# A change to a kernel

A Trainium2 kernel in raw Bass. Each change is traced through the code before it is run; then its result is given, and at the end why.

## The inputs

From the reference program:

~~~python
kernel_name = 'mk_lm_tower_d1_tok_ids512_r4_189e75'
~~~

The reference program's inputs, by name, type and shape:

~~~text
x: int32 [128, 128]
L0_tok_weight: float32 [12500, 128]
L0_tok_num_value: int32 [12500]
L0_tok_is_num: bool [12500]
L0_attn_Wq: float32 [128, 512]
L0_attn_Wkv: float32 [128, 1024]
L0_attn_scale: float32 [8]
L0_attn_mix_pre: float32 [8, 8]
L0_attn_mix_post: float32 [8, 8]
L0_attn_Wout: float32 [512, 128]
L0_attn_bout: float32 [128]
L0_ffn_Wr_sp: float32 [128, 8]
L0_ffn_br_sp: float32 [8]
L0_ffn_Wr_fq: float32 [128, 8]
L0_ffn_br_fq: float32 [8]
L0_ffn_Ws1: float32 [128, 512]
L0_ffn_bs1: float32 [512]
L0_ffn_Ws2: float32 [512, 128]
L0_ffn_bs2: float32 [128]
L0_ffn_W1_sp: float32 [8, 128, 512]
L0_ffn_b1_sp: float32 [8, 512]
L0_ffn_W2_sp: float32 [8, 512, 128]
L0_ffn_b2_sp: float32 [8, 128]
L0_ffn_W1_fq: float32 [8, 128, 512]
L0_ffn_b1_fq: float32 [8, 512]
L0_ffn_W2_fq: float32 [8, 512, 128]
L0_ffn_b2_fq: float32 [8, 128]
~~~

## The kernel

This version passes the check below. Parts that the changes do not touch are left out, as marked.

~~~python
from contextlib import ExitStack
import concourse.bass as bass
from concourse import mybir
F32 = mybir.dt.float32
F32R = mybir.dt.float32r
BF16 = mybir.dt.bfloat16
I32 = mybir.dt.int32
U8 = mybir.dt.uint8
ALU = mybir.AluOpType
ACT = mybir.ActivationFunctionType
X_AXIS = mybir.AxisListType.X
P = 128
VOCAB, D = 12500, 128
B, N = 128, 128
TILES = B * N // P
H, DH = 8, 64
HD = H * DH
HC = HD // P
E, FF = 8, 512
FC = FF // P
CAP = 1280
ROWS = E * CAP
BANKS = 2
RE = BANKS * E
# ... lines 25 to 31 left out
HEAD = 8
# ... lines 33 to 38 stand in the diff
BATCH = 8
LATE = TILES - 2 * BATCH
VR = VOCAB // P
REST = VOCAB - VR * P
VS = VR + 1
VC = 8
CHUNKS = -(-VS // VC)
def need(eng, sem, count, most=None):
    if isinstance(count, int):
        if most is not None:
            count = min(count, most)
        if count <= 0:
            return
    eng.wait_ge(sem, count)
def need_apart(eng, sem, count):
    need(eng, sem, count)
    if not isinstance(count, int):
        eng.nop(nofuse=True)
class Chain:
    def __init__(self, eng, sem):
        self.eng, self.sem, self.n, self.at = eng, sem, 0, None
    def inc(self, ins):
        self.n += 1
        ins.then_inc(self.sem, 1)
# ... lines 63 to 74 left out
        self.at = (i, first, per, self.n)
    def leave(self, rounds):
        _, _, per, before = self.at
        assert self.n - before == per, (self.n - before, per)
        self.n = before + per * rounds
        self.at = None
def pipelined(eng, step, body, first, last, lead, end, chain=None, per=0):
    for t in range(-lead, first * body):
        step(0, t)
    with eng.Fori(first, last) as i:
        if chain:
            chain.enter(i, first, per)
        for k in range(body):
            step(i, k)
        if chain:
            chain.leave(last - first)
    for t in range(last * body, end):
        step(0, t)
def build(nc, x, weight, num_value, is_num, Wq, Wkv, scale, mix_pre, mix_post, Wout, bout,
# ... lines 94 to 101 stand in the diff
        ident = keep("ident", [P, P])
        h_sb = keep("h_sb", [P, TILES * D])
# ... lines 104 to 117 stand in the diff
                    for n in ("M_hi", "M_lo", "N_hi", "N_lo")}
# ... lines 119 to 133 stand in the diff
        self.wr, self.br_b, self.bout_b = sb("wr", [P, RE]), sb("br_b", [P, RE]), sb("bout_b", [P, D])
        self.tri = sb("tri", [P, P], BF16)
        self.ones = sb("ones", [P, P], BF16)
        self.rank, self.rank_i = sb("rank", [P, E]), sb("rank_i", [P, E], I32)
        self.chosen = sb("chosen", [P, (BATCH + 1) * RE], BF16)
# ... lines 139 to 144 stand in the diff
        self.w1_hi, self.w1_lo = sb(f"w1_hi{k}", [P, FF], F32R), sb(f"w1_lo{k}", [P, FF], F32R)
        self.b1_c, self.b2_b = sb(f"b1_{k}", [P, FC]), sb(f"b2_{k}", [P, D])
def load_expert(sp, weights, e, slot, sem):
    W1, b1, W2, b2 = weights
    if len(W1.shape) == 3:
        W1, b1, W2, b2 = (t[bass.ds(e, 1)] for t in weights)
        src = (W1.rearrange("o d f -> (o d) f"), b1.rearrange("o (c p) -> p (o c)", p=P),
               W2.rearrange("o (c p) d -> p (o c) d", p=P), b2.to_broadcast([P, D]))
    else:
        src = (W1, b1.rearrange("(c p) -> p c", p=P), W2.rearrange("(c p) d -> p c d", p=P),
               b2.rearrange("(o d) -> o d", o=1).to_broadcast([P, D]))
    for dst, one in zip((slot.w1[:, :], slot.b1_c[:, :], slot.w2[:, :, :], slot.b2_b[:, :]), src):
        sp.dma_start(dst, one, allow_slow_non_contiguous=True).then_inc(sem, 16)
def split_expert(nc, dve, slot, s_hi, s_lo, count):
    nc.vector.tensor_copy(slot.w1_hi[:, :], slot.w1[:, :]).then_inc(s_hi, 1)
# ... lines 160 to 166 stand in the diff
        return VC if c < CHUNKS - 1 else VS - VC * (CHUNKS - 1)
    def cols(c):
        return slice(c * CH, c * CH + rows_of(c) * D)
    with ExitStack() as s:
        def sb(name, shape, dt=F32):
            return s.enter_context(nc.sbuf_tensor(name, shape, dt))
        def pb(name, width):
            return s.enter_context(nc.psum_tensor(name, [P, width], F32))
        def sem(name):
            return s.enter_context(nc.semaphore(name))
# ... lines 177 to 180 left out
        part = sb("part", [P, 4, VS])
# ... lines 182 to 209 left out
        S = {n: sem("s_" + n) for n in names}
# ... lines 211 to 213 left out
        block = s.enter_context(nc.Block())
# ... lines 215 to 217 left out
        def _(pool):
# ... lines 219 to 256 left out
            for c in range(CHUNKS):
# ... lines 258 to 265 left out
                if c == 0:
# ... lines 267 to 270 left out
                    link.inc(nc.gpsimd.iota(C.rank_i[:, :], [[-1, E]], base=E, channel_multiplier=0))
                    made["rank_i"] = link.n
                if c == 1:
# ... lines 274 to 280 stand in the diff
            sp.dma_start(isn[:, 0:VR], is_num[0:P * VR].rearrange("(p r) -> p r", p=P)).then_inc(S["num"], 16)
# ... lines 282 to 284 left out
            sp.dma_start(h_sb[:, cols(0)], w_main[:, cols(0)]).then_inc(s_row[0], 16)
            for dst, src in ((wq[:, :], Wq), (wkv[:, :], Wkv),
# ... lines 287 to 289 left out
                sp.dma_start(dst, src, allow_slow_non_contiguous=True).then_inc(S["weights"], 16)
# ... lines 291 to 421 left out
        def _(dve):
# ... lines 423 to 476 left out
            dve.wait_ge(S["hi"], 1)
            link.inc(nc.vector.tensor_tensor(mats["M_lo"][:, :], ps_m[:, :], mats["M_hi"][:, :].bitcast(F32), ALU.subtract))
            for half, src in enumerate((ps_t, ps_c)):
                at = slice(half * 512, (half + 1) * 512)
                dve.wait_ge(S["hi"], 2 + half)
                link.inc(nc.vector.tensor_tensor(mats["N_lo"][:, at], src[:, :], mats["N_hi"][:, at].bitcast(F32), ALU.subtract))
            link.wait()
def send(nc, sent, x2, to_row, t, b, sem):
# ... lines 485 to 493 stand in the diff
    with ExitStack() as s:
        def sb(name, shape, dt=F32):
            return s.enter_context(nc.sbuf_tensor(name, shape, dt))
        def pb(name, cols):
            return s.enter_context(nc.psum_tensor(name, [P, cols], F32))
        def sem(name):
            return s.enter_context(nc.semaphore(name))
# ... lines 501 to 504 left out
        xT_hi = sb("xT_hi", [P, 4, 2 * N], F32R)
        xT_lo = sb("xT_lo", [P, 4, 2 * N], F32R)
        w_hi = [sb(f"w_hi{k}", [P, 2, H, N], F32R) for k in range(2)]
        w_lo = [sb(f"w_lo{k}", [P, 2, H, N], F32R) for k in range(2)]
# ... lines 509 to 527 left out
        slot = sb("slot", [P, BATCH * BANKS])
# ... lines 529 to 532 left out
        ps_x = pb("ps_x", 512)
        ps_o = pb("ps_o", 512)
# ... lines 535 to 542 left out
        S = {n: sem("a_" + n) for n in names}
        s_got = [sem(f"a_got{k}") for k in range(8)]
        s_sent = [sem(f"a_sent{k}") for k in range(8)]
        block = s.enter_context(nc.Block())
        def live(i, k):
            return not isinstance(i, int) or 0 <= BODY * i + k < TILES
        def tile(i, k):
            return i * BODY + k
        def group(i, k):
            return i * (BODY // 2) + k // 2
# ... lines 553 to 563 left out
        def _(sp):
            load_expert(sp, bank, 0, first, first.loaded)
            W1, b1, W2, _ = shared
            for dst, src in ((ws1[:, :], W1), (ws2[:, :, :], W2.rearrange("(c p) d -> p c d", p=P)),
                             (bs1_c[:, :], b1.rearrange("(c p) -> p c", p=P))):
                sp.dma_start(dst, src, allow_slow_non_contiguous=True).then_inc(S["head_w"], 16)
            for b in range(BANKS):
# ... lines 571 to 577 stand in the diff
            def step(i, k):
                j = k % 4
                if live(i, k - 2):
                    need(pool, S["rtot"], tile(i, k - 1))
                    need(pool, S["turned"], tile(i, k - 3))
                    nc.gpsimd.tensor_tensor(prob[k % 2][:, :].rearrange("p (g j) -> p g j", g=H),
                                            expd[k % 2][:, :].rearrange("p (g j) -> p g j", g=H),
                                            rtotal[k % 2][:, :].unsqueeze(2).to_broadcast([P, H, N]),
                                            ALU.mult).then_inc(S["normed"], 1)
# ... lines 587 to 628 left out
        def _(pe):
            def step(i, k):
# ... lines 631 to 697 left out
                if live(i, k - 3):
# ... lines 699 to 702 left out
                    for n, (lhs, rhs) in enumerate(((hi, "N_hi"), (hi, "N_lo"), (lo, "N_hi"))):
                        for half in range(2):
                            mm = nc.tensor.matmul(ps_ut[:, half * 512:(half + 1) * 512], lhs,
                                                  mats[rhs][:, half * 512:(half + 1) * 512], start=(n == 0), stop=(n == 2))
                    mm.then_inc(S["u_made"], 1)
                if j == 2 and live(i, k - 10):
# ... lines 709 to 715 stand in the diff
                        pe.wait_ge(S["head_made"], n + 1)
# ... lines 717 to 721 left out
                        mm.then_inc(S["head_turned"], 1)
# ... lines 723 to 768 left out
                    need(act, S["turned"], tile(i, k - 2))
# ... lines 770 to 775 left out
                        need(act, S["scored"], tile(i, 2 * m) - 2)
# ... lines 777 to 805 left out
        def _(dve):
# ... lines 807 to 811 left out
            def step(i, k):
# ... lines 813 to 830 left out
                    need(dve, S["scored"], tile(i, k + 1))
# ... lines 832 to 841 left out
                if live(i, 2 * (k // 2 + 1)):
                    m = k // 2 + 1
                    for q in (2 * (k % 2), 2 * (k % 2) + 1):
                        need(dve, S["w_hi"], group(i, 2 * m) * 4 + q + 1)
                        dst, hi = (w[m % 2][:, :, 2 * q:2 * q + 2, :].rearrange("p b g j -> p g b j") for w in (w_lo, w_hi))
                        nc.vector.tensor_tensor(dst, ps_w[q % 2][:, :].rearrange("p (g b j) -> p g b j", g=2, b=2),
                                                hi.bitcast(F32), ALU.subtract).then_inc(S["w_lo"], 1)
                next(route, None)
                if j in (1, 2) and live(i, k - 8 - (j == 1)):
# ... lines 851 to 854 left out
                    for b in range(2):
# ... lines 856 to 865 stand in the diff
                        link.inc(nc.vector.tensor_copy(n2[:, :, 1], rstd[a][:, 4:8]))
# ... lines 867 to 897 left out
                    nc.vector.tensor_tensor(xT_lo[:, c, :], ps_x[:, 0:2 * N], xT_hi[:, c, :].bitcast(F32), ALU.subtract).then_inc(S["xlo"], 1)
# ... lines 899 to 938 left out
            def router(i, k):
# ... lines 940 to 971 left out
                if at == 3:
# ... lines 973 to 983 left out
                    link.inc(nc.vector.tensor_copy(slots[:, bass.ds(c, BATCH * BANKS)], slot[:, :]))
# ... lines 985 to 1109 stand in the diff
                        nc.tensor.matmul(ps_h[c][:, f, :], hi, xT_hi[c][:, :], start=True, stop=False)
                        nc.tensor.matmul(ps_h[c][:, f, :], lo, xT_hi[c][:, :], start=False, stop=False)
                        mm = nc.tensor.matmul(ps_h[c][:, f, :], hi, xT_lo[c][:, :], start=False, stop=True)
                    mm.then_inc(S["up"], 1)
                if live(i, k - 1):
                    c, w = (k - 1) % 2, side(k - 1)
                    need(pe, S["gelu"], group(i, k))
                    need(pe, S["out"], group(i, k) - 2)
                    for b in range(2):
                        for f in range(FC):
# ... lines 1120 to 1125 stand in the diff
            def step(i, k):
                if live(i, k + 1):
                    c = (k + 1) % 2
                    need(act, S["turned"], group(i, k) + 2)
                    need(act, S["up"], group(i, k))
                    nc.scalar.activation(xT_hi[c][:, :], ps_x[c][:, 0:G], ACT.Copy).then_inc(S["xhi"], 1)
                if live(i, k):
                    c = k % 2
# ... lines 1134 to 1155 stand in the diff
                if live(i, k + 1):
# ... lines 1157 to 1240 stand in the diff
        "L0_ffn_b1_sp", "L0_ffn_W2_sp", "L0_ffn_b2_sp", "L0_ffn_W1_fq", "L0_ffn_b1_fq", "L0_ffn_W2_fq", "L0_ffn_b2_fq"]
# ... lines 1242 to 1255 left out
~~~

## The check

Each version is built for the chip and then run in the instruction-level simulator with its race detector on. The run must end, and the outputs must be finite and agree with the reference within bounds. A version can fail by a data race, a semaphore race, a deadlock, NaN or inf, wrong values, a read of memory that it has not written, or a refusal by the build. The simulator fills memory that was never written with NaN and refuses most reads of bytes that still belong to an earlier tile. The race detector takes semaphore waits and drains, with what follows from them, as order. Queue order serves between TensorE's matmuls and transposes, except in the row-tile case below; on another engine it does not order a compute instruction's write after an earlier compute instruction's read, whatever the distance. It also counts as data races, when nothing orders them, two engines on one PSUM bank and 32-partition quadrant, reads included; two matmuls from different row tiles of one tiling mode into one bank and quadrant; and two Pool instructions in which different Q7 cores both read or both write the same 16 partitions, the cores being counted from each operand's start partition. A wait on an engine's compute instruction covers its earlier compute instructions. Most reads of SBUF or PSUM bytes last written under another tensor's name are refused, padding included.

## Change 1, to the kernel above

~~~diff
--- before.py
+++ after.py
@@ -33,6 +33,9 @@
 ZERO_ROWS = 10
 FILLS = ROWS // P // ZERO_ROWS
 DROPPED = 1 << 20
+WIDE = D + 4
+CLEAR_ROWS = 8
+CLEARS = B * N // P // CLEAR_ROWS
 GROUP = 2 * P
 EACH = CAP // GROUP
 RING = EACH
@@ -94,8 +97,8 @@
           Wr_sp, br_sp, Wr_fq, br_fq, Ws1, bs1, Ws2, bs2,
           W1_sp, b1_sp, W2_sp, b2_sp, W1_fq, b1_fq, W2_fq, b2_fq, out):
     table = nc.dram_tensor("table", (VOCAB, D), F32).ap()
-    sent = [nc.dram_tensor(f"sent_{b}", (ROWS, D), F32).ap() for b in ("sp", "fq")]
-    answered = [nc.dram_tensor(f"answered_{b}", (ROWS, D), F32).ap() for b in ("sp", "fq")]
+    sent = [nc.dram_tensor(f"sent_{b}", (ROWS, WIDE), F32).ap() for b in ("sp", "fq")]
+    answers = [nc.dram_tensor(f"answers_{b}", (B * N, D), F32).ap() for b in ("sp", "fq")]
     with ExitStack() as whole:
         def keep(name, shape, dt=F32):
             return whole.enter_context(nc.sbuf_tensor(name, shape, dt))
@@ -104,14 +107,16 @@
         ids = keep("ids", [P, B], I32)
         slots = keep("slots", [P, TILES * BANKS], I32)
         gates = keep("gates", [P, TILES * BANKS])
-        x2 = [keep(f"x2_{k}", [P, D]) for k in range(16)]
+        x2 = keep("x2", [P, 16, WIDE])
         to_row = [keep(f"to_row{k}", [P, BATCH * BANKS], I32) for k in range(2)]
         norm2 = keep("norm2", [P, TILES * 2])
+        s_scattered = [whole.enter_context(nc.semaphore(f"scattered{k}")) for k in range(RING)]
+        s_cleared = whole.enter_context(nc.semaphore("s_cleared"))
         banks = ((W1_sp, b1_sp, W2_sp, b2_sp), (W1_fq, b1_fq, W2_fq, b2_fq), (Ws1, bs1, Ws2, bs2))
         first = ExpertSlot(keep, 0)
         first.loaded, first.s_hi, first.s_lo = (whole.enter_context(nc.semaphore(n)) for n in ("w_loaded", "w_hi", "w_lo"))
         with ExitStack() as s:
-            zeros = s.enter_context(nc.sbuf_tensor("zeros", [P, ZERO_ROWS * D], F32))
+            zeros = s.enter_context(nc.sbuf_tensor("zeros", [P, ZERO_ROWS, WIDE], F32))
             s_zeroed = s.enter_context(nc.semaphore("s_zeroed"))
             C = RouterConstants(lambda n, shape, dt=F32: s.enter_context(nc.sbuf_tensor(n, shape, dt)))
             mats = {n: s.enter_context(nc.sbuf_tensor(n, [P, H * D], F32R))
@@ -119,15 +124,13 @@
             masked = [s.enter_context(nc.sbuf_tensor(f"masked{k}", [P, H * N], F32)) for k in range(2)]
             off_diag = s.enter_context(nc.sbuf_tensor("off_diag", [P, N], I32))
             setup(nc, x, weight, num_value, is_num, Wq, Wkv, scale, mix_pre, mix_post, Wout,
-                  bout, Wr_sp, br_sp, Wr_fq, br_fq, table, sent, ident, ids, mats, masked, off_diag, h_sb, zeros, C)
+                  bout, Wr_sp, br_sp, Wr_fq, br_fq, table, sent, ident, ids, mats, masked, off_diag, h_sb, zeros, C, x2)
             attention(nc, banks[0], banks[2], first, C, table, sent, ident, h_sb, ids, slots,
-                      gates, norm2, x2, to_row, mats, masked, off_diag, zeros, s_zeroed)
-        acc = keep("acc", [P, TILES * D])
-        rows = [keep(f"rows{k}", [P, 2, D]) for k in range(RING)]
-        s_in = [whole.enter_context(nc.semaphore(f"in{k}")) for k in range(RING)]
-        for which in range(3):
-            feed_forward(nc, which, banks, first, bs2, sent, x2, to_row, answered, ident, h_sb, slots, gates, norm2, acc,
-                         rows, s_in, out.rearrange("b n d -> (b n) d"))
+                      gates, norm2, x2, to_row, mats, masked, off_diag, zeros, s_zeroed, answers, s_cleared)
+        res = [keep(f"res{k}", [P, 2, D]) for k in range(RING)]
+        tokens = [keep(f"tokens{k}", [P, 2], I32) for k in range(RING)]
+        experts(nc, banks, first, sent, x2, to_row, answers, ident, res, tokens, s_scattered, s_cleared)
+        shared_ffn(nc, first, answers, ident, h_sb, gates, norm2, res, s_scattered, out.rearrange("b n d -> (b n) d"))
 class RouterConstants:
     def __init__(self, sb):
         self.power, self.var = sb("power", [P, 8]), sb("var", [P, 8])
@@ -139,6 +142,7 @@
         self.carry = sb("carry", [P, RE])
         self.mv1 = [sb(f"mv1_{k}", [P, 4, 2]) for k in range(2)]
         self.mv2 = [sb(f"mv2_{k}", [P, 4, 2]) for k in range(2)]
+        self.token_i, self.token = sb("token_i", [P, TILES], I32), sb("token", [P, TILES])
 class ExpertSlot:
     def __init__(self, sb, k):
         self.w1, self.w2 = sb(f"w1_{k}", [P, FF]), sb(f"w2_{k}", [P, FC, D])
@@ -160,7 +164,7 @@
     dve.wait_ge(s_hi, count)
     nc.vector.tensor_tensor(slot.w1_lo[:, :], slot.w1[:, :], slot.w1_hi[:, :].bitcast(F32), ALU.subtract).then_inc(s_lo, 1)
 def setup(nc, x, weight, num_value, is_num, Wq, Wkv, scale, mix_pre, mix_post, Wout,
-          bout, Wr_sp, br_sp, Wr_fq, br_fq, table, sent, ident, ids, mats, masked, off_diag, h_sb, zeros, C):
+          bout, Wr_sp, br_sp, Wr_fq, br_fq, table, sent, ident, ids, mats, masked, off_diag, h_sb, zeros, C, x2):
     CH = VC * D
     KR = 2 * VC
     def rows_of(c):
@@ -274,7 +278,11 @@
                     link.wait()
                     link.inc(nc.gpsimd.affine_select(out=C.tri[:, :], in_=C.tri[:, :], compare_op=ALU.is_ge, fill=0.0,
                                                      base=0, pattern=[[1, P]], channel_multiplier=-1))
-            link(nc.gpsimd.memset(zeros[:, :], 0.0))
+            link.inc(nc.gpsimd.memset(x2[:, :, D:WIDE], 0.0))
+            link.inc(nc.gpsimd.iota(C.token_i[:, :], [[P, TILES]], base=0, channel_multiplier=1))
+            link(nc.gpsimd.memset(zeros[:, :, :], 0.0))
+            link.inc(nc.gpsimd.tensor_copy(C.token[:, :], C.token_i[:, :]))
+            link(nc.gpsimd.memset(zeros[:, :, D], float(DROPPED)))
         @block.sync
         def _(sp):
             sp.dma_start(num_i[:, 0:VR], num_value[0:P * VR].rearrange("(p r) -> p r", p=P)).then_inc(S["num"], 16)
@@ -485,9 +493,9 @@
     c = (t % BATCH) * BANKS + b
     nc.gpsimd.indirect_dma_start(
         sent[b], bass.IndirectOffsetOnAxis(ap=to_row[(t // BATCH) % 2][:, c:c + 1], axis=0),
-        x2[t % 16][:, :], None, bounds_check=ROWS - 1, oob_is_err=False).then_inc(sem, 16)
+        x2[:, t % 16, :], None, bounds_check=ROWS - 1, oob_is_err=False).then_inc(sem, 16)
 def attention(nc, bank, shared, first, C, table, sent, ident, h_sb, ids, slots, gates, norm2,
-              x2, to_row, mats, masked, off_diag, zeros, s_zeroed):
+              x2, to_row, mats, masked, off_diag, zeros, s_zeroed, answers, s_cleared):
     BODY, FIRST, LAST, LEAD, END = 16, 2, 7, 12, TILES + 20
     GROUPS, QUADS = TILES // 2, TILES // 4
     LOGIT_COL, CUM_COL = D, D + BATCH * RE
@@ -571,7 +579,12 @@
                 z_t = sent[b].rearrange("(p n r) d -> n p (r d)", p=P, r=ZERO_ROWS)
                 for n in range(FILLS):
                     sp.wait_ge(S["scored"], b * FILLS + n + 1)
-                    sp.dma_start(z_t[n], zeros[:, :]).then_inc(s_zeroed, 16)
+                    sp.dma_start(z_t[n], zeros[:, :, :].rearrange("p r d -> p (r d)")).then_inc(s_zeroed, 16)
+            for b in range(BANKS):
+                a_t = answers[b].rearrange("(p n r) d -> n p r d", p=P, r=CLEAR_ROWS)
+                for n in range(CLEARS):
+                    sp.wait_ge(S["scored"], BANKS * FILLS + 2 * (b * CLEARS + n + 1))
+                    sp.dma_start(a_t[n], zeros[:, 0:CLEAR_ROWS, 0:D]).then_inc(s_cleared, 16)
         @block.gpsimd
         def _(pool):
             link = Chain(pool, S["pchain"])
@@ -709,7 +722,7 @@
                     need(pe, S["x2"], group(i, k - 10) + 2)
                     need(pe, S["xlo"], group(i, k + 2) + 1, GROUPS)
                     for b in range(4):
-                        mm = nc.tensor.transpose(ps_x[:, b * N:(b + 1) * N], x2[(k - 10 + b) % 16][:, :], ident[:, :])
+                        mm = nc.tensor.transpose(ps_x[:, b * N:(b + 1) * N], x2[:, (k - 10 + b) % 16, 0:D], ident[:, :])
                     mm.then_inc(S["x2_turned"], 1)
                 for n in head_stages(i, k):
                     if n < HEAD:
@@ -856,10 +869,12 @@
                         t = t0 + b
                         a = ((t // 4) % 2, t % 4)
                         mean, rs = mv2[a[0]][:, a[1], 0:1], rstd[a[0]][:, 4 + a[1]:5 + a[1]]
-                        ins = nc.vector.tensor_scalar(x2[t % 16][:, :], h_sb[:, bass.ds(tile(i, t) * D, D)], mean, rs,
+                        ins = nc.vector.tensor_scalar(x2[:, t % 16, 0:D], h_sb[:, bass.ds(tile(i, t) * D, D)], mean, rs,
                                                       ALU.subtract, ALU.mult)
                     ins.then_inc(S["x2"], 1)
                     if j == 2:
+                        q0 = (k - 10) % 16
+                        link.inc(nc.vector.tensor_copy(x2[:, q0:q0 + 4, D], C.token[:, bass.ds(tile(i, k - 10), 4)]))
                         n2 = norm2[:, bass.ds(tile(i, k - 10) * 2, 8)].rearrange("p (t c) -> p t c", c=2)
                         a = ((k - 10) // 4) % 2
                         link.inc(nc.vector.tensor_copy(n2[:, :, 0], mv2[a][:, :, 0]))
@@ -985,125 +1000,92 @@
                     nc.vector.tensor_tensor(to_row[((k - 19) // BATCH) % 2][:, :], slot[:, :], over[:, :], ALU.add).then_inc(S["routed"], 1)
             pipelined(dve, step, BODY, FIRST, LAST, LEAD, END, link, VCHAIN)
             link.wait()
-def feed_forward(nc, which, banks, first, bs2, sent, x2, to_row, answered, ident, h_sb, slots, gates, norm2, acc,
-                 rows, s_in, out):
-    routed = which < 2
-    name = ("sp", "fq", "sh")[which]
+def experts(nc, banks, first, sent, x2, to_row, answers, ident, res, tokens, s_scattered, s_cleared):
     G = GROUP
-    GROUPS = EACH * E if routed else B * N // G - HEAD
-    BODY, FIRST, LAST = (2 * EACH, 1, GROUPS // (2 * EACH) - 1) if routed else (4, 1, GROUPS // 4 - 1)
-    PER = BODY * TILES // GROUPS if routed else 2 * BODY
+    GROUPS = EACH * E
+    ALL = BANKS * GROUPS
+    BODY = 2 * EACH
+    PAIRS = ALL // BODY
+    LOOPS = ((1, E // 2 - 1), (E // 2 + 1, PAIRS - 1))
     LOADS = 64
-    BEFORE = which * E
-    INDICES = 4 if which == 2 else 2
+    LATES = TILES - LATE
+    LATE_AT = (*range(BODY), *range(3 * BODY, 3 * BODY + LATES - BODY))
     with ExitStack() as s:
         def sb(n, shape, dt=F32):
-            return s.enter_context(nc.sbuf_tensor(f"{name}_{n}", shape, dt))
+            return s.enter_context(nc.sbuf_tensor(f"ex_{n}", shape, dt))
         def sem(n):
-            return s.enter_context(nc.semaphore(f"{name}_{n}"))
-        slot = [first, ExpertSlot(sb, 1) if routed else None]
+            return s.enter_context(nc.semaphore(f"ex_{n}"))
+        slot = [first, ExpertSlot(sb, 1)]
+        rows = [sb(f"rows{k}", [P, 2, WIDE]) for k in range(RING)]
         xT_hi = [sb(f"xT_hi{k}", [P, G], F32R) for k in range(2)]
         xT_lo = [sb(f"xT_lo{k}", [P, G], F32R) for k in range(2)]
         hid = [sb(f"hid{k}", [P, FC, G]) for k in range(2)]
-        res = [sb(f"res{k}", [P, 2, D]) for k in range(2)]
-        back = [sb(f"back{k}", [P, D]) for k in range(8)] if which else []
-        back_i = [sb(f"back_i{k}", [P, 8], I32) for k in range(INDICES)]
-        part = [sb(f"part{k}", [P, 2, D]) for k in range(2)]
-        ps_x = [s.enter_context(nc.psum_tensor(f"{name}_ps_x{k}", [P, 512], F32)) for k in range(2)]
-        ps_h = [s.enter_context(nc.psum_tensor(f"{name}_ps_h{k}", [P, FC, G], F32)) for k in range(2)]
-        ps_o = [s.enter_context(nc.psum_tensor(f"{name}_ps_o{k}", [P, 512], F32)) for k in range(2)]
-        S = {n: sem(n) for n in ("turned", "xhi", "xlo", "up", "gelu", "down", "out")}
-        S.update({n: sem(n) for n in (("index", "added", "late"), ("index", "added"), ("index", "rows", "part"))[which]})
+        ps_x = [s.enter_context(nc.psum_tensor(f"ex_ps_x{k}", [P, 512], F32)) for k in range(2)]
+        ps_h = [s.enter_context(nc.psum_tensor(f"ex_ps_h{k}", [P, FC, G], F32)) for k in range(2)]
+        ps_o = [s.enter_context(nc.psum_tensor(f"ex_ps_o{k}", [P, 512], F32)) for k in range(2)]
+        S = {n: sem(n) for n in ("turned", "xhi", "xlo", "up", "gelu", "down", "out", "late")}
         S["w_hi"], S["w_lo"] = first.s_hi, first.s_lo
-        s_w = [first.loaded, sem("loaded") if routed else None]
-        s_put = [sem(f"put{k}") for k in range(2)]
-        s_back = [sem(f"back{k}") for k in range(8)] if which else []
-        if which == 2:
-            one_i, one_back, one_out = sb("one_i", [P, 1], I32), sb("one_back", [P, D]), sb("one_out", [P, D])
-            for n in ("one_index", "one_back", "one_out", "one_put"):
-                S[n] = sem(n)
+        s_w = [first.loaded, sem("loaded")]
+        s_in = [sem(f"in{k}") for k in range(RING)]
         block = s.enter_context(nc.Block())
         def live(i, k):
-            return not isinstance(i, int) or 0 <= BODY * i + k < GROUPS
+            return not isinstance(i, int) or 0 <= BODY * i + k < ALL
         def group(i, k):
             return i * BODY + k
         def expert(i, k):
-            return i * 2 + k // EACH if routed else 0
-        def opens(k):
-            return k % EACH == 0
-        def side(w):
-            return (w // EACH) % 2 if routed else 0
+            return i * 2 + k // EACH
+        def side(k):
+            return (k // EACH) % 2
         def opening(i, a):
-            return routed and opens(a) and (not isinstance(i, int) or 0 < BODY * i + a <= GROUPS)
+            return a % EACH == 0 and (not isinstance(i, int) or 0 < BODY * i + a <= ALL)
         def loads(i, a):
-            return (i + a // (2 * EACH) + 1 + (which * E // 2 if side(a) == 0 else 0)) * LOADS
-        def gathered(k):
-            return range(k * PER // BODY, (k + 1) * PER // BODY)
-        def tile(i, t):
-            return i * PER + t + (0 if routed else 2 * HEAD)
-        def round_of(i, t, ring):
-            return i * (PER // ring) + t // ring
-        def head_tile(i, k):
-            if which < 2:
-                return None
-            if isinstance(i, int) and k in (-3, -1, 1):
-                return (2 * HEAD - 2, 2 * HEAD - 1, 0)[(k + 3) // 2], (k + 3) // 2
-            if k % 4 != 1 or not live(i, k):
-                return None
-            return i + k // 4, i + k // 4 + 2
-        def dram_rows(t, i, k):
-            return t[bass.ds((group(i, k) + (0 if routed else HEAD)) * G, G), :].rearrange("(s p) d -> p s d", p=P)
+            return (i + a // BODY + 1) * LOADS
+        def ring(i, k):
+            return i * (BODY // RING) + k // RING
+        def bank_of(i, k, bank):
+            return bank if not isinstance(i, int) else (BODY * i + k) // GROUPS
+        def looped(eng, step):
+            def unrolled(lo, hi):
+                for t in range(lo, hi):
+                    step(0, t, None)
+            unrolled(-4, LOOPS[0][0] * BODY)
+            for bank, (lo, hi) in enumerate(LOOPS):
+                with eng.Fori(lo, hi) as i:
+                    for k in range(BODY):
+                        step(i, k, bank)
+                unrolled(hi * BODY, LOOPS[1][0] * BODY if bank == 0 else ALL + 2)
         @block.sync
         def _(sp):
-            if which == 0:
-                sp.dma_start(part[0][:, 0, :], bs2.rearrange("(o d) -> o d", o=1).to_broadcast([P, D])).then_inc(S["index"], 16)
-            def step(i, k):
+            def step(i, k, bank):
                 a = k + 4
                 if opening(i, a):
-                    need(sp, S["w_lo"], expert(i, a) - 1 + BEFORE)
+                    need(sp, S["w_lo"], expert(i, a) - 1)
                     need_apart(sp, S["down"], group(i, a) - EACH)
                     need_apart(sp, S["out"], group(i, a) - EACH)
+                    b = bank_of(i, a, bank)
+                    load_expert(sp, banks[b], expert(i, a) - b * E, slot[side(a)], s_w[side(a)])
+                if live(i, a):
+                    b = bank_of(i, a, bank)
+                    need(sp, S["xlo"], group(i, a) - RING + 1)
                     if isinstance(i, int) and group(i, a) == GROUPS:
-                        load_expert(sp, banks[which + 1], 0, slot[0], s_w[0])
-                    else:
-                        load_expert(sp, banks[which], expert(i, a), slot[side(a)], s_w[side(a)])
-                if routed and live(i, a) and not (which == 1 and isinstance(i, int) and group(i, a) < 4):
-                    need(sp, S["turned"], group(i, a) - RING + 1)
-                    sp.dma_start(rows[a % RING][:, :, :], dram_rows(sent[which], i, a)).then_inc(s_in[a % RING], 16)
-                if which == 0 and isinstance(i, int) and 0 <= group(i, a) - GROUPS < 4:
-                    sp.wait_ge(S["turned"], group(i, a) - RING + 1)
-                    sp.wait_ge(S["late"], 16 * (TILES - LATE))
-                    sp.dma_start(rows[a % RING][:, :, :], dram_rows(sent[1], i, a - GROUPS)).then_inc(s_in[a % RING], 16)
-                if live(i, k - 1):
-                    need(sp, S["out"], group(i, k))
-                    dst = dram_rows(answered[which], i, k - 1) if routed else dram_rows(out, i, k - 1)
-                    sp.dma_start(dst, res[(k - 1) % 2][:, :, :]).then_inc(s_put[(k - 1) % 2], 16)
-                if head_tile(i, k - 3):
-                    t, n = head_tile(i, k - 3)
-                    need(sp, S["one_out"], n + 1)
-                    sp.dma_start(out[bass.ds(t * P, P), :], one_out[:, :]).then_inc(S["one_put"], 16)
-            pipelined(sp, step, BODY, FIRST, LAST, 4, GROUPS + 2)
-            for k in range(2):
-                sp.wait_ge(s_put[k], 16 * GROUPS // 2)
-            if which == 2:
-                sp.wait_ge(S["one_put"], 16 * 2 * HEAD)
+                        sp.wait_ge(S["late"], 16 * LATES)
+                    src = sent[b][bass.ds((group(i, a) - b * GROUPS) * G, G), :]
+                    sp.dma_start(rows[a % RING][:, :, :], src.rearrange("(s p) d -> p s d", p=P)).then_inc(s_in[a % RING], 16)
+            looped(sp, step)
         @block.tensor
         def _(pe):
-            def step(i, k):
+            def step(i, k, bank):
                 if live(i, k + 1):
-                    c = (k + 1) % 2
-                    if routed:
-                        pe.wait_ge(s_in[(k + 1) % RING], (i * (BODY // RING) + (k + 1) // RING + 1 + which * GROUPS // RING) * 16)
-                    else:
-                        need(pe, S["rows"], group(i, k + 1) + 1)
+                    c, r = (k + 1) % 2, (k + 1) % RING
+                    pe.wait_ge(s_in[r], (ring(i, k + 1) + 1) * 16)
                     need(pe, S["xlo"], group(i, k))
                     for b in range(2):
-                        mm = nc.tensor.transpose(ps_x[c][:, b * P:(b + 1) * P], rows[(k + 1) % (RING if routed else 2)][:, b, :], ident[:, :])
+                        mm = nc.tensor.transpose(ps_x[c][:, b * P:(b + 1) * P], rows[r][:, b, 0:D], ident[:, :])
                     mm.then_inc(S["turned"], 1)
                 if live(i, k):
                     c, w = k % 2, side(k)
                     need(pe, S["xlo"], group(i, k) + 1)
-                    need(pe, S["w_lo"], expert(i, k) + 1 + BEFORE)
+                    need(pe, S["w_lo"], expert(i, k) + 1)
                     need(pe, S["gelu"], group(i, k) - 1)
                     for f in range(FC):
                         hi, lo = slot[w].w1_hi[:, f * P:(f + 1) * P], slot[w].w1_lo[:, f * P:(f + 1) * P]
@@ -1120,6 +1102,155 @@
                             mm = nc.tensor.matmul(ps_o[c][:, b * D:(b + 1) * D], hid[c][:, f, b * P:(b + 1) * P],
                                                   slot[w].w2[:, f, :], start=(f == 0), stop=(f == FC - 1))
                     mm.then_inc(S["down"], 1)
+            looped(pe, step)
+        @block.scalar
+        def _(act):
+            def step(i, k, bank):
+                if live(i, k + 1):
+                    c = (k + 1) % 2
+                    need(act, S["turned"], group(i, k) + 2)
+                    need(act, S["up"], group(i, k))
+                    nc.scalar.activation(xT_hi[c][:, :], ps_x[c][:, 0:G], ACT.Copy).then_inc(S["xhi"], 1)
+                if live(i, k):
+                    c = k % 2
+                    need(act, S["up"], group(i, k) + 1)
+                    need(act, S["down"], group(i, k) - 1)
+                    for f in range(FC):
+                        ins = nc.scalar.activation(hid[c][:, f, :], ps_h[c][:, f, :], ACT.Gelu, bias=slot[side(k)].b1_c[:, f:f + 1])
+                    ins.then_inc(S["gelu"], 1)
+            looped(act, step)
+        @block.vector
+        def _(dve):
+            def step(i, k, bank):
+                a = k + 2
+                if opening(i, a):
+                    dve.wait_ge(s_w[side(a)], loads(i, a))
+                    need(dve, S["up"], group(i, a) - EACH)
+                    split_expert(nc, dve, slot[side(a)], S["w_hi"], S["w_lo"], expert(i, a) + 1)
+                if live(i, k + 1):
+                    c, r = (k + 1) % 2, (k + 1) % RING
+                    need(dve, S["xhi"], group(i, k) + 2)
+                    need(dve, s_scattered[r], ring(i, k + 1) * 32)
+                    nc.vector.tensor_copy(tokens[r][:, :], rows[r][:, :, D])
+                    nc.vector.tensor_tensor(xT_lo[c][:, :], ps_x[c][:, 0:G], xT_hi[c][:, :].bitcast(F32), ALU.subtract).then_inc(S["xlo"], 1)
+                if live(i, k - 1):
+                    c, r = (k - 1) % 2, (k - 1) % RING
+                    need(dve, S["down"], group(i, k))
+                    plus = slot[side(k - 1)].b2_b[:, :].unsqueeze(1).to_broadcast([P, 2, D])
+                    nc.vector.tensor_tensor(res[r][:, :, :], ps_o[c][:, 0:G].rearrange("p (b d) -> p b d", b=2), plus,
+                                            ALU.add).then_inc(S["out"], 1)
+            looped(dve, step)
+        @block.gpsimd
+        def _(pool):
+            pool.wait_ge(s_cleared, 16 * BANKS * CLEARS)
+            def step(i, k, bank):
+                if isinstance(i, int) and k in LATE_AT:
+                    send(nc, sent, x2, to_row, LATE + LATE_AT.index(k), 1, S["late"])
+                if live(i, k - 1):
+                    r, b = (k - 1) % RING, bank_of(i, k - 1, bank)
+                    need_apart(pool, S["out"], group(i, k))
+                    for half in range(2):
+                        nc.gpsimd.indirect_dma_start(
+                            answers[b], bass.IndirectOffsetOnAxis(ap=tokens[r][:, half:half + 1], axis=0),
+                            res[r][:, half, :], None, bounds_check=B * N - 1, oob_is_err=False).then_inc(s_scattered[r], 16)
+            looped(pool, step)
+def shared_ffn(nc, first, answers, ident, h_sb, gates, norm2, res, s_scattered, out):
+    G = GROUP
+    GROUPS = B * N // G - HEAD
+    BODY, FIRST, LAST = 4, 1, GROUPS // 4 - 1
+    BACK = 4
+    LOADS, ALL = 64 * (E + 1), BANKS * EACH * E
+    with ExitStack() as s:
+        def sb(n, shape, dt=F32):
+            return s.enter_context(nc.sbuf_tensor(f"sh_{n}", shape, dt))
+        def sem(n):
+            return s.enter_context(nc.semaphore(f"sh_{n}"))
+        x = [sb(f"x{k}", [P, 2, D]) for k in range(2)]
+        xT_hi = [sb(f"xT_hi{k}", [P, G], F32R) for k in range(2)]
+        xT_lo = [sb(f"xT_lo{k}", [P, G], F32R) for k in range(2)]
+        hid = [sb(f"hid{k}", [P, FC, G]) for k in range(2)]
+        back = [[sb(f"back{b}_{k}", [P, 2, D]) for k in range(BACK)] for b in range(BANKS)]
+        part = [sb(f"part{k}", [P, 2, D]) for k in range(2)]
+        one_back = [sb(f"one_back{b}", [P, D]) for b in range(BANKS)]
+        one_part, one_out = sb("one_part", [P, D]), sb("one_out", [P, D])
+        ps_x = [s.enter_context(nc.psum_tensor(f"sh_ps_x{k}", [P, 512], F32)) for k in range(2)]
+        ps_h = [s.enter_context(nc.psum_tensor(f"sh_ps_h{k}", [P, FC, G], F32)) for k in range(2)]
+        ps_o = [s.enter_context(nc.psum_tensor(f"sh_ps_o{k}", [P, 512], F32)) for k in range(2)]
+        S = {n: sem(n) for n in ("rows", "turned", "xhi", "xlo", "up", "gelu", "down", "based", "half", "part", "out",
+                                 "one_back", "one_based", "one_part", "one_out", "one_put")}
+        s_put = [sem(f"put{k}") for k in range(2)]
+        s_back = [sem(f"back{k}") for k in range(BACK)]
+        block = s.enter_context(nc.Block())
+        def live(i, k):
+            return not isinstance(i, int) or 0 <= BODY * i + k < GROUPS
+        def group(i, k):
+            return i * BODY + k
+        def tile(i, k, b):
+            return (group(i, k) + HEAD) * 2 + b
+        def dram_rows(t, i, k):
+            return t[bass.ds((group(i, k) + HEAD) * G, G), :].rearrange("(s p) d -> p s d", p=P)
+        def head_tile(i, k):
+            if isinstance(i, int) and k in (-3, -1, 1):
+                return (2 * HEAD - 2, 2 * HEAD - 1, 0)[(k + 3) // 2], (k + 3) // 2
+            if k % 4 != 1 or not live(i, k):
+                return None
+            return i + k // 4, i + k // 4 + 2
+        @block.sync
+        def _(sp):
+            for k in range(RING):
+                sp.wait_ge(s_scattered[k], 32 * ALL // RING)
+            def step(i, k):
+                if head_tile(i, k):
+                    t, n = head_tile(i, k)
+                    need(sp, S["one_out"], n)
+                    for b in range(BANKS):
+                        sp.dma_start(one_back[b][:, :], answers[b][bass.ds(t * P, P), :]).then_inc(S["one_back"], 16)
+                a = k + 2
+                if live(i, a):
+                    need(sp, S["part"], group(i, a) - BACK + 1)
+                    for b in range(BANKS):
+                        sp.dma_start(back[b][a % BACK][:, :, :], dram_rows(answers[b], i, a)).then_inc(s_back[a % BACK], 16)
+                if live(i, k - 1):
+                    need(sp, S["out"], group(i, k))
+                    sp.dma_start(dram_rows(out, i, k - 1), res[(k - 1) % 2][:, :, :]).then_inc(s_put[(k - 1) % 2], 16)
+                if head_tile(i, k - 3):
+                    t, n = head_tile(i, k - 3)
+                    need(sp, S["one_out"], n + 1)
+                    sp.dma_start(out[bass.ds(t * P, P), :], one_out[:, :]).then_inc(S["one_put"], 16)
+            pipelined(sp, step, BODY, FIRST, LAST, 4, GROUPS + 2)
+            for k in range(2):
+                sp.wait_ge(s_put[k], 16 * GROUPS // 2)
+            sp.wait_ge(S["one_put"], 16 * 2 * HEAD)
+        @block.tensor
+        def _(pe):
+            def step(i, k):
+                if live(i, k + 1):
+                    c = (k + 1) % 2
+                    need(pe, S["rows"], group(i, k + 1) + 1)
+                    need(pe, S["xlo"], group(i, k))
+                    for b in range(2):
+                        mm = nc.tensor.transpose(ps_x[c][:, b * P:(b + 1) * P], x[c][:, b, :], ident[:, :])
+                    mm.then_inc(S["turned"], 1)
+                if live(i, k):
+                    c = k % 2
+                    need(pe, S["xlo"], group(i, k) + 1)
+                    pe.wait_ge(first.s_lo, BANKS * E + 1)
+                    need(pe, S["gelu"], group(i, k) - 1)
+                    for f in range(FC):
+                        hi, lo = first.w1_hi[:, f * P:(f + 1) * P], first.w1_lo[:, f * P:(f + 1) * P]
+                        nc.tensor.matmul(ps_h[c][:, f, :], hi, xT_hi[c][:, :], start=True, stop=False)
+                        nc.tensor.matmul(ps_h[c][:, f, :], lo, xT_hi[c][:, :], start=False, stop=False)
+                        mm = nc.tensor.matmul(ps_h[c][:, f, :], hi, xT_lo[c][:, :], start=False, stop=True)
+                    mm.then_inc(S["up"], 1)
+                if live(i, k - 1):
+                    c = (k - 1) % 2
+                    need(pe, S["gelu"], group(i, k))
+                    need(pe, S["out"], group(i, k) - 2)
+                    for b in range(2):
+                        for f in range(FC):
+                            mm = nc.tensor.matmul(ps_o[c][:, b * D:(b + 1) * D], hid[c][:, f, b * P:(b + 1) * P],
+                                                  first.w2[:, f, :], start=(f == 0), stop=(f == FC - 1))
+                    mm.then_inc(S["down"], 1)
             pipelined(pe, step, BODY, FIRST, LAST, 4, GROUPS + 2)
         @block.scalar
         def _(act):
@@ -1134,22 +1265,17 @@
                     need(act, S["up"], group(i, k) + 1)
                     need(act, S["down"], group(i, k) - 1)
                     for f in range(FC):
-                        ins = nc.scalar.activation(hid[c][:, f, :], ps_h[c][:, f, :], ACT.Gelu, bias=slot[side(k)].b1_c[:, f:f + 1])
+                        ins = nc.scalar.activation(hid[c][:, f, :], ps_h[c][:, f, :], ACT.Gelu, bias=first.b1_c[:, f:f + 1])
                     ins.then_inc(S["gelu"], 1)
             pipelined(act, step, BODY, FIRST, LAST, 4, GROUPS + 2)
         @block.vector
         def _(dve):
             def step(i, k):
-                a = k + 2
-                if opening(i, a):
-                    dve.wait_ge(s_w[side(a)], loads(i, a))
-                    need(dve, S["up"], group(i, a) - EACH)
-                    split_expert(nc, dve, slot[side(a)], S["w_hi"], S["w_lo"], expert(i, a) + 1 + BEFORE)
-                if not routed and live(i, k + 2):
+                if live(i, k + 2):
                     need(dve, S["turned"], group(i, k) + 1)
                     for b in range(2):
-                        t = tile(i, 2 * (k + 2) + b)
-                        ins = nc.vector.tensor_scalar(rows[k % 2][:, b, :], h_sb[:, bass.ds(t * D, D)],
+                        t = tile(i, k + 2, b)
+                        ins = nc.vector.tensor_scalar(x[k % 2][:, b, :], h_sb[:, bass.ds(t * D, D)],
                                                       norm2[:, bass.ds(t * 2, 1)], norm2[:, bass.ds(t * 2 + 1, 1)],
                                                       ALU.subtract, ALU.mult)
                     ins.then_inc(S["rows"], 1)
@@ -1157,84 +1283,54 @@
                     c = (k + 1) % 2
                     need(dve, S["xhi"], group(i, k) + 2)
                     nc.vector.tensor_tensor(xT_lo[c][:, :], ps_x[c][:, 0:G], xT_hi[c][:, :].bitcast(F32), ALU.subtract).then_inc(S["xlo"], 1)
-                if which == 1 and live(i, k - 1):
-                    for t in gathered(k - 1):
-                        n = tile(i, t)
-                        dve.wait_ge(s_back[t % 8], (round_of(i, t, 8) + 1) * 16)
-                        a = acc[:, bass.ds(n * D, D)]
-                        nc.vector.scalar_tensor_tensor(a, back[t % 8][:, :], gates[:, bass.ds(n * 2, 1)], a,
-                                                       ALU.mult, ALU.add).then_inc(S["added"], 1)
                 if live(i, k - 1):
-                    c = (k - 1) % 2
-                    if which == 2:
-                        need(dve, S["out"], group(i, k) - 2)
-                        for b in range(2):
-                            t = 2 * (k - 1) + b
-                            n = tile(i, t)
-                            dve.wait_ge(s_back[t % 8], (round_of(i, t, 8) + 1) * 16)
-                            ins = nc.vector.scalar_tensor_tensor(part[c][:, b, :], back[t % 8][:, :], gates[:, bass.ds(n * 2 + 1, 1)],
-                                                                 acc[:, bass.ds(n * D, D)], ALU.mult, ALU.add)
-                        ins.then_inc(S["part"], 1)
+                    c, r = (k - 1) % 2, (k - 1) % BACK
+                    need(dve, S["out"], group(i, k) - 2)
+                    dve.wait_ge(s_back[r], (i * (BODY // BACK) + (k - 1) // BACK + 1) * 32)
+                    need(dve, S["based"], group(i, k))
+                    for b in range(2):
+                        t = tile(i, k - 1, b)
+                        ins = nc.vector.scalar_tensor_tensor(part[c][:, b, :], back[0][r][:, b, :], gates[:, bass.ds(t * 2, 1)],
+                                                             h_sb[:, bass.ds(t * D, D)], ALU.mult, ALU.add)
+                    ins.then_inc(S["half"], 1)
+                    need(dve, S["half"], group(i, k))
+                    for b in range(2):
+                        t = tile(i, k - 1, b)
+                        ins = nc.vector.scalar_tensor_tensor(part[c][:, b, :], back[1][r][:, b, :], gates[:, bass.ds(t * 2 + 1, 1)],
+                                                             part[c][:, b, :], ALU.mult, ALU.add)
+                    ins.then_inc(S["part"], 1)
                     need(dve, S["down"], group(i, k))
                     need(dve, s_put[c], (i * (BODY // 2) + (k - 1) // 2) * 16)
-                    if which == 2:
-                        need(dve, S["part"], group(i, k))
-                        plus = part[c][:, :, :]
-                    else:
-                        plus = slot[side(k - 1)].b2_b[:, :].unsqueeze(1).to_broadcast([P, 2, D])
-                    nc.vector.tensor_tensor(res[c][:, :, :], ps_o[c][:, 0:G].rearrange("p (b d) -> p b d", b=2), plus,
+                    need(dve, S["part"], group(i, k))
+                    nc.vector.tensor_tensor(res[c][:, :, :], ps_o[c][:, 0:G].rearrange("p (b d) -> p b d", b=2), part[c][:, :, :],
                                             ALU.add).then_inc(S["out"], 1)
                 if head_tile(i, k - 2):
                     t, n = head_tile(i, k - 2)
-                    dve.wait_ge(S["one_back"], (n + 1) * 16)
+                    dve.wait_ge(S["one_back"], (n + 1) * 32)
+                    dve.wait_ge(S["one_based"], n + 1)
                     need(dve, S["one_put"], n * 16)
-                    nc.vector.scalar_tensor_tensor(one_out[:, :], one_back[:, :], gates[:, bass.ds(t * 2 + 1, 1)],
-                                                   acc[:, bass.ds(t * D, D)], ALU.mult, ALU.add).then_inc(S["one_out"], 1)
-                if head_tile(i, k):
-                    t, n = head_tile(i, k)
-                    need(dve, S["one_out"], n)
-                    nc.vector.tensor_copy(one_i[:, :], slots[:, bass.ds(t * 2 + 1, 1)]).then_inc(S["one_index"], 1)
-                a = k + (3 if which == 2 else 1)
-                if which and live(i, a):
-                    ts = gathered(a)
-                    nc.vector.tensor_copy(back_i[a % INDICES][:, 0:2 * len(ts)],
-                                          slots[:, bass.ds(tile(i, ts[0]) * 2, 2 * len(ts))]).then_inc(S["index"], 1)
+                    nc.vector.scalar_tensor_tensor(one_part[:, :], one_back[0][:, :], gates[:, bass.ds(t * 2, 1)],
+                                                   h_sb[:, bass.ds(t * D, D)], ALU.mult, ALU.add).then_inc(S["one_part"], 1)
+                    dve.wait_ge(S["one_part"], n + 1)
+                    nc.vector.scalar_tensor_tensor(one_out[:, :], one_back[1][:, :], gates[:, bass.ds(t * 2 + 1, 1)],
+                                                   one_part[:, :], ALU.mult, ALU.add).then_inc(S["one_out"], 1)
             pipelined(dve, step, BODY, FIRST, LAST, 4, GROUPS + 2)
         @block.gpsimd
         def _(pool):
-            if which == 0:
-                pool.wait_ge(S["index"], 16)
-                per = TILES // 16
-                with pool.Fori(0, 16) as i:
-                    at = bass.ds(i * (per * D), per * D)
-                    nc.gpsimd.tensor_tensor(acc[:, at].rearrange("p (t d) -> p t d", t=per),
-                                            h_sb[:, at].rearrange("p (t d) -> p t d", t=per),
-                                            part[0][:, 0, :].unsqueeze(1).to_broadcast([P, per, D]), ALU.add).then_inc(S["added"], 1)
-                for t in range(LATE, TILES):
-                    send(nc, sent, x2, to_row, t, 1, S["late"])
-                pool.wait_ge(S["added"], 16)
-                pool.wait_ge(S["late"], 16 * (TILES - LATE))
-                return
-            bank = which - 1
+            pool.wait_ge(first.loaded, LOADS)
             def step(i, k):
                 if head_tile(i, k):
-                    _, n = head_tile(i, k)
-                    need_apart(pool, S["one_index"], n + 1)
-                    nc.gpsimd.indirect_dma_start(one_back[:, :], None, answered[bank],
-                                                 bass.IndirectOffsetOnAxis(ap=one_i[:, 0:1], axis=0)).then_inc(S["one_back"], 16)
-                a = k + (2 if which == 2 else 0)
-                if not live(i, a):
-                    return
-                ts = gathered(a)
-                c = a % INDICES
-                need_apart(pool, S["index"], group(i, a) + 1)
-                for n, t in enumerate(ts):
-                    nc.gpsimd.indirect_dma_start(back[t % 8][:, :], None, answered[bank],
-                                                 bass.IndirectOffsetOnAxis(ap=back_i[c][:, 2 * n + bank:2 * n + bank + 1], axis=0)
-                                                 ).then_inc(s_back[t % 8], 16)
+                    t, _ = head_tile(i, k)
+                    nc.gpsimd.tensor_tensor(h_sb[:, bass.ds(t * D, D)], h_sb[:, bass.ds(t * D, D)], first.b2_b[:, :],
+                                            ALU.add).then_inc(S["one_based"], 1)
+                if live(i, k):
+                    need_apart(pool, S["rows"], group(i, k) + 1)
+                    at = bass.ds(tile(i, k, 0) * D, 2 * D)
+                    nc.gpsimd.tensor_tensor(h_sb[:, at].rearrange("p (t d) -> p t d", t=2), h_sb[:, at].rearrange("p (t d) -> p t d", t=2),
+                                            first.b2_b[:, :].unsqueeze(1).to_broadcast([P, 2, D]), ALU.add).then_inc(S["based"], 1)
             pipelined(pool, step, BODY, FIRST, LAST, 4, GROUPS + 2)
 PCHAIN = 12
-VCHAIN = 92
+VCHAIN = 96
 _INS = ["x", "L0_tok_weight", "L0_tok_num_value", "L0_tok_is_num", "L0_attn_Wq", "L0_attn_Wkv", "L0_attn_scale",
         "L0_attn_mix_pre", "L0_attn_mix_post", "L0_attn_Wout", "L0_attn_bout", "L0_ffn_Wr_sp", "L0_ffn_br_sp",
         "L0_ffn_Wr_fq", "L0_ffn_br_fq", "L0_ffn_Ws1", "L0_ffn_bs1", "L0_ffn_Ws2", "L0_ffn_bs2", "L0_ffn_W1_sp",
~~~

### Trace

1. The diff, in order.
 - Constants: WIDE=132, CLEAR_ROWS=8, CLEARS=16384/128/8=16.
 - `build`: `sent` is 132 wide; `answers` replaces `answered`; x2 becomes one [P,16,132] tensor; `s_scattered[5]` and `s_cleared` are new; `zeros` is [P,10,132]; `acc` goes; `res` and `tokens` are kept, after the inner stack closes.
 - `RouterConstants`: `token_i`, `token`.
 - `setup`: x2 tail memset, iota, zeros memsets.
 - `send`, attention: the new x2 slices, 32 clearing DMAs, a token copy, VCHAIN 96.
 - Feed-forward is split into `experts` (80 groups, scatter to answers) and `shared_ffn` (plain reads, bias added to h_sb on Pool).

2. Setup on Pool. Are the token column and padding written before the sends? `memset(x2[:, :, D:WIDE])` writes columns 128..131 and DVE later writes column 128. iota gives 128t+p; `link(memset(zeros))` follows it and the float copy comes next. The final `link(memset(zeros[:, :, D], DROPPED))` closes setup. 2^20 and all tokens are exact in fp32.

3. Token copy at j==2. With k=4m+2 the pair steps cover tiles 4m-8..4m-5, which is k-10..k-7; q0 is 0, 4, 8 or 12. It follows both x2 writes of those tiles, so their reuse waits come before it. Sends wait on `routed`, a later DVE increment, which covers it. One extra link.inc at four k values per body of 16 gives 92+4=96, equal to VCHAIN.

4. Fills and clears. FILLS=8, so fills use scored 1..16. Clears wait for 16+2=18 up to 16+64=80, at most TILES=128. No hang. The source `zeros[:, 0:8, 0:D]` excludes the DROPPED column, so answers become zero. Pool waits `s_cleared` >= 16*2*16=512 before any scatter, which orders DRAM.

5. Experts trips. PAIRS=8, LOOPS=((1,3),(5,7)): steps -4..9, groups 10..29, 30..49, 50..69, 70..81. In the first loop a reaches group 33, below 40; in the second k-1 starts at 49, handled as bank 1 (49>=40). At a=80, b=2 and expert 16-16=0 loads the shared weights into slot 0; DVE waits (0+8+1)*64=576 and leaves w_lo 17, which `shared_ffn` waits for. LATE_AT has 10+6=16 entries, the last at step 35; sp waits 256 at step 36 and needs only groups already loaded. No cycle.

6. Ring of rows and tokens. PE waits s_in; ACT waits turned; DVE waits xhi, copies tokens, then increments xlo; the next rows DMA waits xlo. That orders tokens after the load and before the overwrite. s_scattered[r] rises by 32 per round, and tokens[r] waits ring*32; group 5 waits 32. Pool's scatter waits `out`, which covers the older tokens copy. Over 80 groups each ring semaphore reaches 16*32=512, the count sp waits for.

7. Who owned the bytes of `res` before? Kept allocations end with `first`; then the inner stack allocates `zeros` first, 10*132*4=5280 bytes. That stack closes after attention, and the next allocation is `res`, 5*1024=5120 bytes. With scoped allocation res0..res4 take the bytes of zeros. The clearing DMAs read zeros up to 7*528+512=4208, so they overlap res0..res3 and the first 112 bytes of res4.

8. Is the clearing read finished before the first res write? The DMAs are issued by sp in attention with only `.then_inc(s_cleared, 16)`. sp never waits for it. `s_cleared` is a new name, so unchanged left-out lines cannot wait on it, and its one wait is `pool.wait_ge(s_cleared, ...)` at the start of experts. An engine barrier at a block's end would order the issue of these sp DMAs, not their completion.

9. Follow DVE for group 0. It waits s_w only for openings after group 0, `xhi`, `s_scattered[0]` >= 0 (which `need` drops), then `down` >= 1, and writes res[0]. `down` derives from PE, ACT and s_in[0] of a rows DMA. Pool's wait does not enter this chain. Could s_in[0], from a later DMA of the same sp queue, imply the clears? The Trainium skill, "DMA: Bandwidth & Descriptors", states that completion is not FIFO per issuing engine and that only the full semaphore count means that all data landed. So groups 0..4 likely write res without order against the clearing reads. From group 5 on, s_scattered >= 32 brings in Pool's wait. In time the clears are issued from scored 80 at the latest and probably end early; that is duration, not order. The old fills had s_zeroed, passed to attention as well; the clears have no counterpart there.

10. Other reuse: slot 1 starts after tokens, beyond the clears' last byte 4208. The tokens touch the tail of zeros read by fills, whose s_zeroed wait is in left-out lines.

11. Shared part. sp first waits all s_scattered, then loads back; DVE's res writes follow s_back, so scatters no longer read res. Two DMAs per back slot give 32 per round, and the DVE wait matches. part is written in place after `half`; one_part is rewritten only after one_put >= 16n, which implies the prior one_out. Pool adds b2 after loaded 576 and, for the group tiles, after `rows`; head tiles 0..15 wait one_based. Head indices: k=-3,-1,1 give tiles 14,15,0, and later k=4m+1 give 1..13. DVE and GpSimd operands are all SBUF except ps reads on DVE, as the skill's PSUM page permits.

12. Space: attention grows by 160+256+1024 bytes plus nothing large; the total has left-out terms and cannot be formed. acc's 64 KiB leaves the later phases.

13. Weighing: indices, counts and loop hand-overs agree. The one open access is DVE's first res writes over zeros while the clearing DMAs have no wait on that path. Values would be right in practice, so the forecast is a reported data race, with doubt only over how the queue and block end are treated.

Verdict before the run: it fails with a data race (chance of passing: 36 in 100).

### Result

The version passed the check.

## Why change 1 passed

A near version read memory that it had not written, or went out of bounds:

~~~text
RuntimeError: Attempt to read data for sbuf tensor x2 (id: 11) accessed memory that's partially uninitialized
~~~

From that version to this one:

~~~diff
--- before.py
+++ after.py
@@ -125,5 +125,5 @@
             off_diag = s.enter_context(nc.sbuf_tensor("off_diag", [P, N], I32))
             setup(nc, x, weight, num_value, is_num, Wq, Wkv, scale, mix_pre, mix_post, Wout,
-                  bout, Wr_sp, br_sp, Wr_fq, br_fq, table, sent, ident, ids, mats, masked, off_diag, h_sb, zeros, C)
+                  bout, Wr_sp, br_sp, Wr_fq, br_fq, table, sent, ident, ids, mats, masked, off_diag, h_sb, zeros, C, x2)
             attention(nc, banks[0], banks[2], first, C, table, sent, ident, h_sb, ids, slots,
                       gates, norm2, x2, to_row, mats, masked, off_diag, zeros, s_zeroed, answers, s_cleared)
@@ -165,5 +165,5 @@
     nc.vector.tensor_tensor(slot.w1_lo[:, :], slot.w1[:, :], slot.w1_hi[:, :].bitcast(F32), ALU.subtract).then_inc(s_lo, 1)
 def setup(nc, x, weight, num_value, is_num, Wq, Wkv, scale, mix_pre, mix_post, Wout,
-          bout, Wr_sp, br_sp, Wr_fq, br_fq, table, sent, ident, ids, mats, masked, off_diag, h_sb, zeros, C):
+          bout, Wr_sp, br_sp, Wr_fq, br_fq, table, sent, ident, ids, mats, masked, off_diag, h_sb, zeros, C, x2):
     CH = VC * D
     KR = 2 * VC
@@ -279,4 +279,5 @@
                     link.inc(nc.gpsimd.affine_select(out=C.tri[:, :], in_=C.tri[:, :], compare_op=ALU.is_ge, fill=0.0,
                                                      base=0, pattern=[[1, P]], channel_multiplier=-1))
+            link.inc(nc.gpsimd.memset(x2[:, :, D:WIDE], 0.0))
             link.inc(nc.gpsimd.iota(C.token_i[:, :], [[P, TILES]], base=0, channel_multiplier=1))
             link(nc.gpsimd.memset(zeros[:, :, :], 0.0))
~~~

The sensitive place is the widened send. `send` hands the indirect DMA `x2[:, t % 16, :]`, 132 fp32 columns per row. The vector engine writes only two parts: `x2[:, t % 16, 0:D]`, columns 0 to 127, and `x2[:, q0:q0 + 4, D]`, column 128. Columns 129 to 131 have no other printed writer.

`link.inc(nc.gpsimd.memset(x2[:, :, D:WIDE], 0.0))` in `setup` fills columns 128 to 131 of all 16 slots. Attention, which overwrites column 128 and sends, comes later. The near version lacks that memset and the `x2` argument that carries it. Its message, "sbuf tensor x2 ... partially uninitialized", names the tensor. The reading instruction is likely the scatter in `send`, since the transpose reads only `0:D`. The rule comes from the check and the message: for most reads, every byte the instruction reads must have been written, even padding that no result uses. Columns 129 to 131 never affect a value, because `tokens` takes only column `D` and the transpose takes `0:D`.

The counts also agree: VCHAIN is 92 + 4 = 96, Pool waits for 512 on `s_cleared`, and each `s_scattered` ends at 512.

The trace in hindsight. Step 9 went wrong, and step 13 rested on it. Step 7 also assumed that `res` takes the bytes of `zeros`, without a printed address. Step 9 also said that groups 0 to 4 write `res` without order, which is too wide: at step 4 the vector engine waits `s_scattered[0]` >= 32 for group 5's tokens before it writes `res` for group 3. That wait brings in Pool's wait on `s_cleared`, so only the writes of groups 0 to 2 lack a printed path from Pool's wait.

In the print `pool.wait_ge(s_cleared, 16 * BANKS * CLEARS)` does not reach the vector engine's first `res` writes. Printed code alone showed no wait on `s_cleared` in that path, but not a race either. The pass shows that the checker found order there, or no overlap, and no run separates the two. The skill's DMA page, that a DMA's full semaphore count is what proves it landed, still stands, and the pass does not settle the chip (not run).

Step 2 asked the right question and its memset answer was right, but step 13 gave it no weight. The other recounted numbers hold: 4208 bytes, steps 30 to 35, 576 and w_lo 17.

To carry over. When a row sent by DMA is widened, list the writer of every added column, padding included, before the first send. Before forecasting a race on reused bytes across a block's end, establish both the overlap and what the checker takes that end to order.
